# A change to a kernel

A Trainium2 kernel in Tile for eight cores. Each change is traced through the code before it is run; then its result is given, and at the end why.

## The inputs

From the reference program:

~~~python
kernel_name = 'mk_xattn_ffn_d2_seqx_r4_950988'
~~~

The reference program's inputs, by name, type and shape, before any split over the cores:

~~~text
x: bfloat16 [2, 1024, 256]
ctx_768: bfloat16 [2, 64, 192]
L0_xattn_Wq: bfloat16 [256, 256]
L0_xattn_bq: bfloat16 [256]
L0_xattn_Wk: bfloat16 [192, 256]
L0_xattn_bk: bfloat16 [256]
L0_xattn_Wv: bfloat16 [192, 256]
L0_xattn_bv: bfloat16 [256]
L0_xattn_W1: bfloat16 [256, 512]
L0_xattn_b1: bfloat16 [512]
L0_xattn_W2: bfloat16 [512, 256]
L0_xattn_b2: bfloat16 [256]
L0_ffn_wi: bfloat16 [1024, 256]
L0_ffn_bi: bfloat16 [1024]
L0_ffn_wo: bfloat16 [256, 1024]
L0_ffn_bo: bfloat16 [256]
L0_ffn_lora_A: bfloat16 [8, 16, 256]
L0_ffn_lora_B: bfloat16 [8, 1024, 16]
L0_ffn_gate_w: bfloat16 [8, 256]
L0_ffn_gate_b: bfloat16 [8]
L1_xattn_Wq: bfloat16 [256, 256]
L1_xattn_bq: bfloat16 [256]
L1_xattn_Wk: bfloat16 [192, 256]
L1_xattn_bk: bfloat16 [256]
L1_xattn_Wv: bfloat16 [192, 256]
L1_xattn_bv: bfloat16 [256]
L1_ffn_weight: bfloat16 [256, 256]
L1_ffn_disha: bfloat16 [64, 256]
~~~

## The kernel

This version passes the check below.

~~~python
import concourse.tile as tile
from concourse import mybir
import concourse.bass as bass
from concourse.libnrt import PhysicalAddress, get_dma_mask_from_physical, logical_to_physical_core_id
ACTF = mybir.ActivationFunctionType
ALU = mybir.AluOpType
AX = mybir.AxisListType
BF = mybir.dt.bfloat16
F32 = mybir.dt.float32
EPS = 1e-5
ORDER = (
    "xcp.0.1.s mx.0.0 v0 v0c.s S.0.1 qm.1 qc.1.s mx.0.1 sc_.0.0 sc_.0.1 mT.0 mTc.0.v ws wsub.v S.1.0 mx.1.0 S.1.1 pr.0.0 "
    "ex.0.0 pr.0.1 pa sc_.1.1 ex.0.1 mx.1.1 mT.1 pv.0 mTc.1.v rd_.0 o_.0 pac.s pb sc_.1.0 pr.1.0 otr.0 ex.1.0 pbc.v pr.1.1 "
    "ex.1.1 wem oc.0.v h.0.0 h.0.1 wec.v sndA sndB hr.0.0.v hr.0.1.s pv.1 rd_.1 o_.1 kv kvc yb.0 y.0 x1c.0.s otr.1 oc.1.v "
    "yb.1 bn.1.0 xtr.1.0 xcp.1.0.v h.1.0 ag_.1.0 rstd.1.0 h.1.1 g.0 im.0.0 hr.1.0.s sdt.0 hr.1.1.v gl.0 ta.0 im.0.1 tb.0.0 "
    "y.1 sdc.0.s ib.0.0 ib.0.1 x1c.1.s tb.0.1 vsa.0.g vse.0 xtr.1.1 ltr.0 bn.1.1 ag_.1.1 rstd.1.1 am xcp.1.1.v lc.0.s vsb.0 "
    "g.1 gl.1 ta.1 tb.1.0 im.1.1 il.0.0.0 tb.1.1 vsa.1.g as_ r1.0.0.s sdt.1 asb il.0.1.0 r1.0.1.s im.1.0 il.0.0.1 ltr.1 "
    "il.0.1.1 sdc.1.v ib.1.0 zb.0 vse.1 r2.0.0 lc.1.s il.1.0.0 r1.1.0.s r2.0.1 z.0.0 z.0.1 il.1.1.0 ib.1.1 vsb.1 il.1.0.1 "
    "x2_.0 bn.2.0 r1.1.1.s cm r2.1.0 xb.0 cc_.s xtr.2.0 il.1.1.1 vt xcp.2.0.s ag_.2.0 rstd.2.0 r2.1.1 zb.1 sm.0 sa.0 se.0 "
    "z.1.0 z.1.1 wm.0 x2_.1 bn.2.1 vcm ag_.2.1 vtc.s pn.0.g xtr.2.1 vcc.s wu.2 xcp.2.1.v ptr.0 ptc.0.v sm.1 rstd.2.1 sa.1 "
    "se.1 om.0 wu.4 bn.3.0 x3c.0.s xb.1 ag_.3.0 rstd.3.0 pn.1.v ptr.1 ptc.1.v res_.0 wm.1 om.1 bn.3.1 ag_.3.1 rstd.3.1 "
    "x3c.1.v res_.1 wu.1 wu.3 wu.0 wu.5 "
)
def input_shard_spec():
    eight = ("core_a", "core_b", "hbm")
    return {
        "x": ("core_a", ("core_b", "hbm"), None),
        "ctx_768": ("core_a", None, None),
        "L0_ffn_wi": (eight, None),
        "L0_ffn_wo": (None, eight),
        "L0_ffn_lora_A": (eight, None, None),
        "L0_ffn_lora_B": (None, eight, None),
        "L0_ffn_gate_w": (eight, None),
        "L1_ffn_weight": (eight, None),
        "L1_ffn_disha": (None, eight),
        "L1_xattn_Wq": (eight, None),
    }
def kernel(tc, ins, outs):
    nc = tc.nc
    out = outs[0]
    sy, sc, gp, ve = nc.sync, nc.scalar, nc.gpsimd, nc.vector
    with (
        tc.sbuf_pool(name="const", bufs=1) as cp,
        tc.sbuf_pool(name="work", bufs=1) as wp,
        tc.psum_pool(name="ps", bufs=1) as pp,
    ):
        pid = nc.sync.partition_id()
        wallA = wp.tile([128, 8, 290], BF, name="wallA")
        wallB = wp.tile([128, 8, 512], BF, name="wallB")
        every = [wp.tile([128, 8, 256], BF, name="every%d" % t) for t in range(2)]
        pieces = ((0, 0, 64), (0, 64, 128), (1, 0, 48), (1, 48, 96), (1, 96, 128))
        with tc.collective(replica_groups=[list(range(8))], shared_outs=[e[:] for e in every] + [wallA[:], wallB[:]], sems=len(pieces) + 2) as cc:
            with tc.manual_schedule(engines=None):
                res = body(tc, ins, cp, wp, pp, cc, wallA, wallB)
            for arm in tc.SwitchCoreId([mybir.EngineType.Pool], n=128):
                rank = arm.logical % 8
                if rank == 0:
                    cc.wait_entry_barrier(synchronizes=[e[:] for e in every])
                    for sem, (t, lo, hi) in zip(cc.sems[2:], pieces):
                        cc.wait_inc(sem, 3 * 16 + 4 * 8, acquire=[every[t][lo:hi]])
                    continue
                pa = PhysicalAddress.from_phys(logical_to_physical_core_id(arm.logical - rank, arm.node_id_4), node_id=arm.node_id_4)
                mask = get_dma_mask_from_physical(arm.pa.phys, pa.phys)
                for sem, (t, lo, hi) in zip(cc.sems[2:], pieces):
                    cc.remote_dma(every[t][lo:hi, rank, :], res[t][lo:hi, :], remote_sem=sem, pid=pa.pnc, routing_id=pa.rid, dma_engine_mask=mask)
        with tc.If(pid == 0):
            outv = out.rearrange("b (q t p) d -> t p (b q) d", p=128, t=2)
            for t, lo, hi in pieces:
                if lo == 0:
                    sy.dma_start(out=outv[t][:, 0, :], in_=res[t][:])
                sy.dma_start(out=outv[t][lo:hi, 1:8, :], in_=every[t][lo:hi, 1:8, :])
def body(tc, ins, cp, wp, pp, cc, wallA, wallB):
    nc = tc.nc
    sy, sc, gp, ve = nc.sync, nc.scalar, nc.gpsimd, nc.vector
    sc.preload_act_table_set("natural_log_exp_and_others")
    def wide():
        return pp.tile([128, 512], F32, name="wide", tag="wide", bufs=4)
    def rot():
        return pp.tile([128, 512], F32, name="rot", tag="rot", bufs=4)
    def trp():
        return pp.tile([128, 8, 128], BF, name="trp", tag="rot", bufs=4)
    def load(eng, shape, src, name):
        t = cp.tile(shape, BF, name=name)
        eng.dma_start(out=t[:], in_=src if isinstance(src, bass.AP) else src[:, :])
        return t
    def mm(o, l, r, start, stop):
        nc.tensor.matmul(o, lhsT=l, rhs=r, start=start, stop=stop)
    def macc(o, l, r, start=False):
        nc.tensor.matmul(o, lhsT=l, rhs=r, start=start, stop=True, skip_group_check=True)
    def flat(ap):
        return ap.rearrange("p a b -> p (a b)")
    def flat2(t):
        return t[:].rearrange("p j i d -> p (j i d)")
    def copy(eng, o, i):
        if eng is sc:
            sc.copy(out=o, in_=i)
        else:
            eng.tensor_copy(o, i)
    def zero(eng, ap):
        eng.memset(ap.bitcast(F32), 0.0)
    ident = cp.tile([128, 128], BF, name="ident")
    zero(ve, ident[:])
    gp.affine_select(out=ident[:], in_=ident[:], compare_op=ALU.not_equal, fill=1.0, base=0, pattern=[[-1, 128]], channel_multiplier=1)
    def tr(o, i):
        k = i.shape[0]
        nc.tensor.transpose(o, i, ident[0:k, 0:k])
    x_sb = cp.tile([128, 2, 256], BF, name="x_sb")
    sy.dma_start(out=x_sb[:, 0, :], in_=ins["x"][0][0:128, :])
    ctx = load(sc, [64, 192], ins["ctx_768"][0], "ctx")
    wk = load(sy, [96, 2, 256], ins["L0_xattn_Wk"].rearrange("(c p) h -> p c h", p=96), "wk")
    sy.dma_start(out=x_sb[:, 1, :], in_=ins["x"][0][128:256, :])
    row = {}
    def rowtile(eng, names):
        t = cp.tile([128, sum(n for _, n in names)], BF, name="rows_" + names[0][0])
        zero(eng, t[:])
        o = 0
        for k, n in names:
            row[k] = t[:, o:o + n]
            o += n
    def rowload(eng, k, full, n):
        eng.dma_start(out=row[k][0:1, :], in_=ins[full].rearrange("(o d) -> o d", o=1))
    ones = cp.tile([128, 256], BF, name="ones")
    ve.memset(ones[:, 0:128], 1.0)
    rowtile(ve, [("bk", 256), ("bq", 256)])
    rowtile(ve, [("bv", 256)])
    rowload(sc, "bk", "L0_xattn_bk", 256)
    wq = load(sy, [128, 2, 256], ins["L0_xattn_Wq"].rearrange("(c p) h -> p c h", p=128), "wq")
    wis = load(sy, [128, 256], ins["L0_ffn_wi"], "wis")
    las = cp.tile([17, 256], BF, name="las")
    sy.dma_start(out=las[0:16, :], in_=ins["L0_ffn_lora_A"][0])
    sy.dma_start(out=las[16:17, :], in_=ins["L0_ffn_gate_w"][:, :])
    wv = load(sy, [96, 2, 256], ins["L0_xattn_Wv"].rearrange("(c p) h -> p c h", p=96), "wv")
    b1c, b1f = cp.tile([128, 4], BF, name="b1c"), cp.tile([128, 4], F32, name="b1f")
    wgt = load(sy, [32, 256], ins["L1_ffn_weight"], "wgt")
    wos = load(sy, [128, 2, 128], ins["L0_ffn_wo"].rearrange("(c p) f -> p c f", p=128), "wos")
    lbs = load(sy, [128, 8, 16], ins["L0_ffn_lora_B"].rearrange("e p r -> p e r"), "lbs")
    dis = cp.tile([128, 32], BF, name="dis")
    zero(gp, dis[:])
    sy.dma_start(out=dis[0:64, :], in_=ins["L1_ffn_disha"][:, :])
    wq1 = cp.tile([128, 256], BF, name="wq1")
    zero(gp, wq1[:])
    sy.dma_start(out=wq1[0:32, :], in_=ins["L1_xattn_Wq"][:, :])
    w1 = load(sy, [128, 2, 512], ins["L0_xattn_W1"].rearrange("(c p) h -> p c h", p=128), "w1")
    w2 = load(sy, [128, 4, 256], ins["L0_xattn_W2"].rearrange("(c p) h -> p c h", p=128), "w2")
    sy.dma_start(out=b1c[:], in_=ins["L0_xattn_b1"].rearrange("(f p) -> p f", p=128))
    bkv = cp.tile([128, 3, 2], BF, name="bkv")
    sy.dma_start(out=bkv[:, 0, :], in_=ins["L1_xattn_bk"].rearrange("(j p) -> p j", p=128))
    wk1 = load(sy, [96, 2, 256], ins["L1_xattn_Wk"].rearrange("(c p) h -> p c h", p=96), "wk1")
    sy.dma_start(out=bkv[:, 1, :], in_=ins["L1_xattn_bv"].rearrange("(j p) -> p j", p=128))
    wv1 = load(sy, [96, 2, 256], ins["L1_xattn_Wv"].rearrange("(c p) h -> p c h", p=96), "wv1")
    sy.dma_start(out=bkv[:, 2, :], in_=ins["L1_xattn_bq"].rearrange("(j p) -> p j", p=128))
    gbr = cp.tile([128, 8], BF, name="gbr")
    sy.dma_start(out=gbr[:], in_=ins["L0_ffn_gate_b"].rearrange("(o d) -> o d", o=1).to_broadcast([128, 8]))
    cpow = cp.tile([128, 2], F32, name="cpow")
    epst = cp.tile([128, 1], F32, name="epst")
    ve.memset(epst[:], EPS)
    vaug = cp.tile([128, 8, 34], BF, name="vaug")
    zero(ve, flat(vaug[:]))
    ve.memset(vaug[0:64, :, 32:33], 1.0)
    ve.memset(vaug[64:128, :, 33:34], 1.0)
    rowtile(ve, [("bi", 1024)])
    kmask = cp.tile([128, 8], BF, name="kmask")
    ve.tensor_reduce(out=kmask[:], in_=ident[:].rearrange("p (h d) -> p h d", d=16), axis=AX.X, op=ALU.max)
    sel = cp.tile([128, 16, 64], BF, name="sel")
    sc.copy(out=sel[:], in_=ident[:, 0:16].unsqueeze(2).to_broadcast([128, 16, 64]))
    wtile = wide()
    def warm(k, n=128):
        for _ in range(k):
            mm(wtile[:, 0:n], ones[:, 0:128], ident[:, 0:n], True, True)
    ctxT = cp.tile([96, 2, 2, 64], BF, name="ctxT")
    kblk = [cp.tile([128, 8, 64], BF, name="kblk%d" % j) for j in range(2)]
    kT = cp.tile([128, 2, 64], BF, name="kT")
    def ctx_t():
        ps = trp()
        for c in range(2):
            tr(ps[0:96, c, 0:64], ctx[:, c * 96:(c + 1) * 96])
        copy(sc, ctxT[:], ps[0:96, 0:2, 0:64].unsqueeze(2).to_broadcast([96, 2, 2, 64]))
    kps = {}
    def key_bias():
        kps[0] = rot()
        for j in range(2):
            macc(kps[0][:, j * 64:(j + 1) * 64], row["bk"][:, j * 128:(j + 1) * 128], ones[:, 0:64], j == 0)
    def key_mm():
        for j in range(2):
            for c in range(2):
                macc(kps[0][:, j * 64:(j + 1) * 64], wk[:, c, j * 128:(j + 1) * 128], ctxT[:, c, 0, :])
        sc.mul(out=flat(kT[:]), in_=kps[0][:, 0:128], mul=0.25)
    def k_blk(j, eng):
        eng.tensor_tensor(out=kblk[j][:], in0=kT[:, j, :].unsqueeze(1).to_broadcast([128, 8, 64]), in1=kmask[:].unsqueeze(2).to_broadcast([128, 8, 64]), op=ALU.mult)
    def two(shape, name, dt=BF):
        return [wp.tile(shape, dt, name="%s_%d" % (name, t)) for t in range(2)]
    xn0 = two([128, 256], "xn0")
    xT0, xT1, xT2 = (two([128, 2, 128], n) for n in ("xT0", "xT1", "xT2"))
    qT, nm, nmT = two([128, 2, 128], "qT"), two([128, 128], "nm"), two([128, 128], "nmT")
    for t in range(2):
        zero(ve, nmT[t][:])
    sd, sdT = two([128, 128], "sd"), two([128, 128], "sdT")
    P = two([128, 8, 128], "P")
    rd, o_sb, oT = two([128, 8, 2], "rd", F32), two([128, 8, 2, 16], "o"), two([128, 2, 128], "oT")
    hT = [two([128, 2, 128], "hT%d" % t) for t in range(2)]
    x1, x2, x3, res = (two([128, 256], n) for n in ("x1", "x2", "x3", "res"))
    st, ag, rs = ([two(s, n + str(i), F32) for i in range(4)] for s, n in (([128, 6], "st"), ([128, 2], "ag"), ([128, 1], "rs")))
    m8, d8, e8, vs = two([128, 8], "m8", F32), two([128, 8], "d8", F32), two([128, 11], "e8", F32), two([128, 1], "vs", F32)
    gate = two([128, 8], "gate", F32)
    ix, ixf = two([128, 8], "ix", mybir.dt.uint32), two([128, 2], "ixf", F32)
    tm, tmT = two([128, 2, 128], "tm"), two([128, 2, 128], "tmT")
    H1, H = ([two([128, 4, 128], n + str(i)) for i in range(2)] for n in ("H1", "H"))
    s1, n1, p1, pT = two([128, 64], "s1", F32), two([128, 3], "n1", F32), two([128, 64], "p1", F32), two([128, 128], "pT")
    ln, pn1 = two([128, 1], "ln", F32), two([128, 128], "pn1")
    steps = {}
    def step(fn):
        steps[fn.__name__] = fn
        return fn
    ps = {}
    def tr_into(tag, key, srcs, alloc=None):
        ps[key] = (alloc or trp)()
        for c, src in enumerate(srcs):
            tr(ps[key][0:src.shape[1], c, 0:src.shape[0]], src)
    def halves(ap):
        return [ap[:, c * 128:(c + 1) * 128] for c in range(2)]
    def ln_rstd(i, t):
        sc.activation(out=ln[t][:], in_=ag[i][t][:, 1:2], func=ACTF.Ln, bias=epst[:])
        sc.activation(out=rs[i][t][:], in_=ln[t][:], func=ACTF.Exp, scale=-0.5)
    def normed(i, t, src, xn):
        ve.tensor_scalar(out=xn[t][:], in0=src, scalar1=ag[i][t][:, 0:1], scalar2=rs[i][t][:], op0=ALU.subtract, op1=ALU.mult)
    def XS(i, t):
        return x_sb[:, t, :] if i == 0 else ps["o", t][:, 0:256] if i == 3 else (x1, x2)[i - 1][t][:]
    XN, XT = {0: xn0}, {0: xT0, 1: xT1, 2: xT2}
    @step
    def bn(e, i, t):
        ve.bn_stats(out=st[i][t][:], in_=XS(i, t))
    @step
    def ag_(e, i, t):
        ve.bn_aggr(out=ag[i][t][:], in_=st[i][t][:])
    @step
    def rstd(e, i, t):
        if e is gp:
            gp.tensor_tensor(out=ln[t][:], in0=ag[i][t][:, 1:2], in1=epst[:], op=ALU.add)
            gp.tensor_tensor(out=rs[i][t][:], in0=ln[t][:], in1=cpow[:, 1:2], op=ALU.pow)
        else:
            ln_rstd(i, t)
        if i == 1:
            sc.activation(out=sd[t][:, 0:1], in_=ln[t][:], func=ACTF.Exp, scale=0.5)
    @step
    def sdt(e, t):
        tr_into("rot", ("sd", t), [sd[t][:]])
    @step
    def sdc(e, t):
        copy(e, sdT[t][0:1, :], ps["sd", t][0:1, 0, :])
    @step
    def norm(e, i, t):
        normed(i, t, XS(i, t), XN[i])
    @step
    def xtr(e, i, t):
        tr_into("rot", ("xt", i, t), halves((xn0, x1, x2)[i][t][:]))
    @step
    def xcp(e, i, t):
        copy(e, XT[i][t][:], ps["xt", i, t][:, 0:2, :])
    @step
    def qb(e, t):
        p = ps["q", t] = rot()
        for j in range(2):
            macc(p[:, j * 128:(j + 1) * 128], row["bq"][:, j * 128:(j + 1) * 128], ones[:, 0:128], j == 0)
    @step
    def qm(e, t):
        for j in range(2):
            for c in range(2):
                macc(ps["q", t][:, j * 128:(j + 1) * 128], wq[:, c, j * 128:(j + 1) * 128], xT0[t][:, c, :])
    @step
    def qc(e, t):
        copy(e, flat(qT[t][:]), ps["q", t][:, 0:256])
    @step
    def S(e, t, j):
        p = ps["S", t, j] = wide()
        mm(p[:], qT[t][:, j, :], flat(kblk[j][:]), True, True)
    @step
    def mx(e, t, j):
        ve.tensor_reduce(out=nm[t][:, j * 8:(j + 1) * 8], in_=ps["S", t, j][:].rearrange("p (h k) -> p h k", k=64), axis=AX.X, op=ALU.max, negate=True)
    @step
    def mT(e, t):
        tr_into("rot", ("mT", t), [nm[t][:]])
    @step
    def mTc(e, t):
        copy(e, nmT[t][0:16, :], ps["mT", t][0:16, 0, :])
    @step
    def sc_(e, t, j):
        p = ps["sT", t, j] = wide()
        for a in range(4):
            macc(p[:, a * 128:(a + 1) * 128], flat(kblk[j][:, 2 * a:2 * a + 2, :]), qT[t][:, j, :], a == 0)
    @step
    def pr(e, t, j):
        for a in range(4):
            jp = j * 4 + a
            macc(ps["sT", t, j][:, a * 128:(a + 1) * 128], flat(sel[:, 2 * jp:2 * jp + 2, :]), nmT[t][:])
    @step
    def ex(e, t, j):
        sc.activation(out=flat(P[t][:, 4 * j:4 * j + 4, :]), in_=ps["sT", t, j][:], func=ACTF.Exp)
    @step
    def pv(e, t):
        p = ps["pv", t] = rot()
        for jp in range(8):
            mm(p[:, jp * 34:(jp + 1) * 34], P[t][:, jp, :], vaug[:, jp, :], True, True)
    @step
    def rd_(e, t):
        ve.reciprocal(out=rd[t][:], in_=ps["pv", t][:, 0:272].rearrange("p (j c) -> p j c", c=34)[:, :, 32:34])
    @step
    def o_(e, t):
        v = ps["pv", t][:, 0:272].rearrange("p (j c) -> p j c", c=34)
        ve.tensor_tensor(out=o_sb[t][:], in0=v[:, :, 0:32].rearrange("p j (i d) -> p j i d", i=2), in1=rd[t][:].unsqueeze(3).to_broadcast([128, 8, 2, 16]), op=ALU.mult)
    @step
    def otr(e, t):
        tr_into("rot", ("ot", t), halves(flat2(o_sb[t])))
    @step
    def oc(e, t):
        copy(e, oT[t][:], ps["ot", t][:, 0:2, :])
    @step
    def h(e, t, k):
        ps["h", t, k] = wide()
        for f in range(2):
            for c in range(2):
                macc(ps["h", t, k][:, f * 128:(f + 1) * 128], w1[:, c, (2 * k + f) * 128:(2 * k + f + 1) * 128], oT[t][:, c, :], f == 0 and c == 0)
    def relu(e, o, i):
        if e is sc:
            sc.activation(out=o, in_=i, func=ACTF.Relu)
        else:
            ve.tensor_scalar(out=o, in0=i, scalar1=0.0, scalar2=None, op0=ALU.max)
    @step
    def hr(e, t, k):
        for f in (2 * k, 2 * k + 1):
            o, i = hT[t][k][:, f % 2, :], ps["h", t, k][:, (f % 2) * 128:(f % 2 + 1) * 128]
            if e is sc:
                sc.activation(out=o, in_=i, func=ACTF.Relu, bias=b1f[:, f:f + 1])
            else:
                ve.tensor_scalar(out=o, in0=i, scalar1=b1f[:, f:f + 1], scalar2=0.0, op0=ALU.add, op1=ALU.max)
    @step
    def yb(e, t):
        p = ps["y", t] = rot()
        mm(p[:, 0:256], ones[:, 0:128], row["b2"], True, False)
        mm(p[:, 0:256], ident[:], x_sb[:, t, :], False, False)
    @step
    def y(e, t):
        for f in range(4):
            mm(ps["y", t][:, 0:256], hT[t][f // 2][:, f % 2, :], w2[:, f, :], False, f == 3)
    @step
    def x1c(e, t):
        copy(e, x1[t][:], ps["y", t][:, 0:256])
    def g3(t):
        return ps["g", t][:, 0:136].rearrange("p (e r) -> p e r", r=17)
    @step
    def g(e, t):
        ps["g", t] = rot()
        for c in range(2):
            macc(g3(t), xT1[t][:, c, :], wallA[:, :, 256 + c * 17:256 + (c + 1) * 17], c == 0)
    @step
    def gl(e, t):
        ve.scalar_tensor_tensor(out=gate[t][:], in0=g3(t)[:, :, 16], scalar=rs[1][t][:], in1=gbr[:], op0=ALU.mult, op1=ALU.add)
    @step
    def ta(e, t):
        ve.max(out=m8[t][:], in_=gate[t][:])
        ve.max_index(out=ix[t][:], in_max=m8[t][:], in_values=gate[t][:])
        ve.tensor_copy(ixf[t][:], ix[t][:, 0:2])
    @step
    def tb(e, t, k):
        ve.scalar_tensor_tensor(out=tm[t][:, k, :].rearrange("p (e r) -> p e r", r=16), in0=eio[:], scalar=ixf[t][:, k:k + 1], in1=g3(t)[:, :, 0:16], op0=ALU.is_equal, op1=ALU.mult)
    @step
    def vsa(e, t):
        e.tensor_scalar(out=d8[t][:], in0=m8[t][:], scalar1=m8[t][:, 0:1], scalar2=None, op0=ALU.subtract)
    @step
    def vse(e, t):
        sc.activation(out=e8[t][:, 0:8], in_=d8[t][:], func=ACTF.Exp, accum_out=e8[t][:, 8:9])
    @step
    def vsb(e, t):
        ve.reciprocal(out=e8[t][:, 9:10], in_=e8[t][:, 8:9])
        ve.tensor_scalar(out=e8[t][:, 10:11], in0=e8[t][:, 0:1], scalar1=e8[t][:, 1:2], scalar2=e8[t][:, 9:10], op0=ALU.add, op1=ALU.mult)
        ve.tensor_tensor(out=vs[t][:], in0=e8[t][:, 10:11], in1=rs[1][t][:], op=ALU.mult)
    @step
    def ltr(e, t):
        p = ps["lt", t] = rot()
        macc(p[:, 0:128], tm[t][:, 0, :], ident[:], True)
        macc(p[:, 128:256], tm[t][:, 1, :], ident[:])
        macc(p[:, 128:256], tm[t][:, 0, :], nident[:])
    @step
    def lc(e, t):
        copy(e, flat(tmT[t][:]), ps["lt", t][:, 0:256])
    @step
    def im(e, t, b):
        p = ps["i", t, b] = wide()
        for i in range(4):
            for c in range(2):
                macc(p[:, i * 128:(i + 1) * 128], wallA[:, 4 * b + i, c * 128:(c + 1) * 128], xT1[t][:, c, :], i == 0 and c == 0)
    @step
    def ib(e, t, b):
        for i in range(4):
            f = 4 * b + i
            macc(ps["i", t, b][:, i * 128:(i + 1) * 128], row["bi"][:, f * 128:(f + 1) * 128], sdT[t][:])
    @step
    def il(e, t, b, k):
        for i in range(4):
            macc(ps["i", t, b][:, i * 128:(i + 1) * 128], wallB[:, 4 * b + i, 0:128], tmT[t][:, k, :])
    @step
    def r1(e, t, b):
        relu(e, flat(H1[b][t][:]), ps["i", t, b][:])
    @step
    def r2(e, t, b):
        ve.scalar_tensor_tensor(out=flat(H[b][t][:]), in0=ps["i", t, b][:], scalar=0.0, in1=flat(H1[b][t][:]), op0=ALU.max, op1=ALU.add)
    @step
    def zb(e, t):
        p = ps["z", t] = rot()
        mm(p[:, 0:256], sdT[t][:], row["bo"], True, False)
    @step
    def z(e, t, b):
        for i in range(4):
            mm(ps["z", t][:, 0:256], H[b][t][:, i, :], wallB[:, 4 * b + i, 256:512], False, b == 1 and i == 3)
    @step
    def x2_(e, t):
        ve.scalar_tensor_tensor(out=x2[t][:], in0=ps["z", t][:, 0:256], scalar=vs[t][:], in1=x1[t][:], op0=ALU.mult, op1=ALU.add)
    @step
    def sm(e, t):
        p = ps["s", t] = rot()
        for c in range(2):
            mm(p[:, 0:64], xT2[t][:, c, :], a1[:, c, :], c == 0, c == 1)
    @step
    def sa(e, t):
        ve.scalar_tensor_tensor(out=s1[t][:], in0=ps["s", t][:, 0:64], scalar=rs[2][t][:], in1=c1[:], op0=ALU.mult, op1=ALU.add)
        ve.tensor_reduce(out=n1[t][:, 0:1], in_=s1[t][:], axis=AX.X, op=ALU.max, negate=True)
    @step
    def se(e, t):
        sc.activation(out=p1[t][:], in_=s1[t][:], func=ACTF.Exp, bias=n1[t][:, 0:1], accum_out=n1[t][:, 1:2])
    @step
    def pn(e, t):
        if e is gp:
            gp.tensor_tensor(out=n1[t][:, 2:3], in0=n1[t][:, 1:2], in1=cpow[:, 0:1], op=ALU.pow)
            gp.tensor_tensor(out=pn1[t][:, 0:64], in0=p1[t][:], in1=n1[t][:, 2:3].to_broadcast([128, 64]), op=ALU.mult)
        else:
            ve.reciprocal(out=n1[t][:, 2:3], in_=n1[t][:, 1:2])
            ve.tensor_scalar(out=pn1[t][:, 0:64], in0=p1[t][:], scalar1=n1[t][:, 2:3], scalar2=None, op0=ALU.mult)
    @step
    def ptr(e, t):
        tr_into("rot", ("p", t), [pn1[t][:]])
    @step
    def ptc(e, t):
        copy(e, pT[t][0:64, :], ps["p", t][0:64, 0, :])
    @step
    def xb(e, t):
        p = ps["o", t] = wide()
        macc(p[:, 0:256], ident[:], x2[t][:], True)
    @step
    def wm(e, t):
        for c in range(2):
            macc(ps["o", t][:, 256:512], xT2[t][:, c, :], weff(c))
    @step
    def om(e, t):
        macc(ps["o", t][:], pT[t][:], vcat[:])
    @step
    def x3c(e, t):
        copy(e, x3[t][:], ps["o", t][:, 0:256])
    @step
    def res_(e, t):
        ve.scalar_tensor_tensor(out=res[t][:], in0=ps["o", t][:, 256:512], scalar=rs[3][t][:], in1=x3[t][:], op0=ALU.mult, op1=ALU.add)
    @step
    def wu(e, k):
        p = wide()
        mm(p[:], ones[:, 0:128], flat(sel[:, 0:8, :]), True, True)
    @step
    def v0(e):
        p = ps["v0"] = rot()
        macc(p[:, 0:256], ones[:, 0:128], row["bv"], True)
        for c in range(2):
            macc(p[:, 0:256], flat(ctxT[:, c]), wv[:, c, :])
    @step
    def v0c(e):
        v4 = ps["v0"][:, 0:256].rearrange("p (j i d) -> p j i d", i=2, d=16)
        copy(e, vaug[0:64, :, 0:16], v4[0:64, :, 0, :])
        copy(e, vaug[64:128, :, 16:32], v4[64:128, :, 1, :])
    mineA = cp.tile([128, 290], BF, name="mineA")
    mineB = cp.tile([128, 512], BF, name="mineB")
    def weff(c):
        return wallB[:, :, 128 + c * 32:128 + (c + 1) * 32]
    wmean = cp.tile([128, 2], F32, name="wmean")
    wjunk2 = cp.tile([128, 256], BF, name="wjunk2")
    wic, lac = cp.tile([128, 256], BF, name="wic"), cp.tile([128, 256], BF, name="lac")
    @step
    def iw(e):
        sc.activation(out=wjunk2[:], in_=wis[:], func=ACTF.Copy, scale=1.0 / 256, accum_out=wmean[:, 0:1])
    @step
    def lw(e):
        sc.activation(out=wjunk2[0:17, :], in_=las[:], func=ACTF.Copy, scale=1.0 / 256, accum_out=wmean[0:17, 1:2])
    @step
    def iwb(e):
        e.tensor_scalar(out=wic[:], in0=wis[:], scalar1=wmean[:, 0:1], scalar2=None, op0=ALU.subtract)
    @step
    def lwb(e):
        e.tensor_scalar(out=lac[0:17, :], in0=las[:], scalar1=wmean[0:17, 1:2], scalar2=None, op0=ALU.subtract)
    @step
    def pa(e):
        tr_into("rot", "pa", halves(wic[:]) + halves(lac[:]))
    @step
    def pac(e):
        copy(e, mineA[:, 0:256], flat(ps["pa"][:, 0:2, :]))
        copy(e, mineA[:, 256:290].rearrange("p (c r) -> p c r", r=17), ps["pa"][:, 2:4, 0:17])
    def gather(wall, mine, sem, pattern="R p f -> S p R f"):
        inc = cc.remote_dma_broadcast_einops(wall[:], mine[:], remote_sem=sem, repeat=pattern)
        cc.wait_inc(sem, inc, acquire=[wall[:]])
    @step
    def sndA(e):
        gather(wallA, mineA, cc.sems[0])
        gp.tensor_copy(b1f[:], b1c[:])
        gp.iota(eio[:], pattern=[[1, 8], [0, 16]], base=0, channel_multiplier=0, allow_small_or_imprecise_dtypes=True)
        gp.tensor_scalar(out=nident[:], in0=ident[:], scalar1=-1.0, scalar2=None, op0=ALU.mult)
        for t in range(2):
            zero(gp, sdT[t][:])
            zero(gp, sd[t][:])
        zero(gp, flat(k1T[:]))
        zero(gp, flat(v1T[:]))
        zero(gp, vcat[64:128, :])
        gp.memset(cpow[:, 0:1], -1.0)
        gp.memset(cpow[:, 1:2], -0.5)
    @step
    def sndB(e):
        gather(wallB, mineB, cc.sems[1])
        gp.tensor_scalar(out=row["bo"][0:1, :], in0=row["bo"][0:1, :], scalar1=2.0, scalar2=None, op0=ALU.mult)
        zero(gp, aT[64:128, :])
        for t in range(2):
            zero(gp, pT[t][64:128, :])
            zero(gp, pn1[t][:])
    @step
    def pb(e):
        tr_into("rot", "pb", [wos[:, 0, :], wos[:, 1, :], flat(lbs[:])] + halves(wq1[:]))
    @step
    def pbc(e):
        copy(e, mineB[:, 256:512], flat(ps["pb"][:, 0:2, :]))
        copy(e, mineB[:, 0:128], ps["pb"][:, 2, :])
        copy(e, mineB[:, 192:256].rearrange("p (j r) -> p j r", r=32), ps["pb"][:, 3:5, 0:32])
    wsum = cp.tile([32, 1], F32, name="wsum")
    wjunk = cp.tile([32, 256], BF, name="wjunk")
    wcn = cp.tile([128, 256], BF, name="wcn")
    k1T = cp.tile([128, 2, 128], BF, name="k1T")
    v1T = cp.tile([128, 2, 128], BF, name="v1T")
    vcat = cp.tile([128, 512], BF, name="vcat")
    aT = cp.tile([128, 256], BF, name="aT")
    ajunk = cp.tile([64, 256], BF, name="ajunk")
    asum = cp.tile([64, 1], F32, name="asum")
    a1 = cp.tile([128, 2, 64], BF, name="a1")
    c1 = cp.tile([128, 64], F32, name="c1")
    @step
    def ws(e):
        sc.activation(out=wjunk[:], in_=wgt[:], func=ACTF.Copy, scale=1.0 / 256, accum_out=wsum[:])
    @step
    def wsub(e):
        e.tensor_scalar(out=wcn[0:32, :], in0=wgt[:], scalar1=wsum[:], scalar2=None, op0=ALU.subtract)
    @step
    def wem(e):
        p = ps["we"] = rot()
        for c in range(2):
            macc(p[:, c * 32:(c + 1) * 32], wcn[:, c * 128:(c + 1) * 128], ident[:, 0:32], c == 0)
        for c in range(2):
            macc(p[:, c * 32:(c + 1) * 32], flat(rep[:]), dis[:])
    @step
    def wec(e):
        copy(e, mineB[:, 128:192], ps["we"][:, 0:64])
    @step
    def kv(e):
        p = ps["kv"] = rot()
        for j in range(2):
            for c in range(2):
                macc(p[:, j * 64:(j + 1) * 64], wk1[:, c, j * 128:(j + 1) * 128], ctxT[:, c, 0, :], j == 0 and c == 0)
                macc(p[:, 128 + j * 64:128 + (j + 1) * 64], wv1[:, c, j * 128:(j + 1) * 128], ctxT[:, c, 0, :])
    @step
    def kvc(e):
        for i, o in enumerate((k1T, v1T)):
            ve.tensor_tensor(out=o[:, :, 0:64], in0=ps["kv"][:, i * 128:(i + 1) * 128].rearrange("p (j k) -> p j k", j=2), in1=bkv[:, i, :].unsqueeze(2).to_broadcast([128, 2, 64]), op=ALU.add)
    @step
    def vt(e):
        tr_into("rot", "vt", [v1T[:, c, :] for c in range(2)])
    @step
    def vtc(e):
        copy(e, vcat[0:64, 0:256], flat(ps["vt"][0:64, 0:2, :]))
    @step
    def vcm(e):
        p = ps["vc"] = rot()
        for c in range(2):
            mm(p[:, 0:256], v1T[:, c, :], weff(c), c == 0, c == 1)
    @step
    def vcc(e):
        copy(e, vcat[0:64, 256:512], ps["vc"][0:64, 0:256])
    @step
    def am(e):
        p = ps["a"] = rot()
        for j in range(2):
            macc(p[:, 256:320], bkv[:, 2, j:j + 1].to_broadcast([128, 128]), k1T[:, j, 0:64], j == 0)
        for j in range(2):
            macc(p[:, 0:256], k1T[:, j, :], wallB[:, :, 192 + j * 32:192 + (j + 1) * 32])
    @step
    def as_(e):
        sc.activation(out=ajunk[:], in_=ps["a"][0:64, 0:256], func=ACTF.Copy, scale=1.0 / 256, accum_out=asum[:])
    @step
    def asb(e):
        ve.tensor_scalar(out=aT[0:64, :], in0=ps["a"][0:64, 0:256], scalar1=asum[:], scalar2=None, op0=ALU.subtract)
        ve.tensor_copy(c1[:], ps["a"][:, 256:320])
    @step
    def cm(e):
        tr_into("rot", "cm", halves(aT[:]))
    @step
    def cc_(e):
        copy(e, a1[:], ps["cm"][:, 0:2, 0:64])
    def run(order):
        for word in order.split():
            name, *args = word.split(".")
            eng = {"v": ve, "s": sc, "g": gp}.get(args[-1] if args else None)
            if eng:
                args = args[:-1]
            steps[name](eng, *map(int, args))
    eio = cp.tile([128, 8, 16], F32, name="eio")
    rep = cp.tile([128, 2, 64], BF, name="rep")
    nident = cp.tile([128, 128], BF, name="nident")
    rowtile(ve, [("bo", 256)])
    warm(12)
    run("bn.0.0 ag_.0.0 rstd.0.0")
    rowtile(ve, [("b2", 256)])
    for k, full, n in (("bq", "L0_xattn_bq", 256), ("bv", "L0_xattn_bv", 256), ("b2", "L0_xattn_b2", 256)):
        rowload(gp, k, full, n)
    rowload(sy, "bi", "L0_ffn_bi", 1024)
    rowload(sy, "bo", "L0_ffn_bo", 256)
    ctx_t()
    warm(3)
    key_bias()
    warm(1)
    key_mm()
    run("norm.0.0 bn.0.1 xtr.0.0 xcp.0.0.v ag_.0.1 rstd.0.1 qb.0")
    warm(2)
    k_blk(0, ve)
    k_blk(1, gp)
    for t in range(2):
        zero(gp, nm[t][:])
    zero(gp, lac[:])
    zero(gp, wcn[:])
    run("norm.0.1 qm.0 qc.0.s qb.1 S.0.0 xtr.0.1")
    run("iw lw iwb.g lwb.g")
    gp.memset(rep[0:64], -1.0 / 64)
    zero(gp, flat(rep[64:128]))
    gp.affine_select(out=rep[0:64], in_=rep[0:64], compare_op=ALU.not_equal, fill=63.0 / 64, base=0, pattern=[[0, 2], [-1, 64]], channel_multiplier=1)
    run(ORDER)
    return res
~~~

## The check

Each version is built for the chip and then run in the instruction-level simulator with its race detector on. The run must end, and the outputs must be finite and agree with the reference within bounds. A version can fail by a data race, a semaphore race, a deadlock, NaN or inf, wrong values, a read of memory that it has not written, or a refusal by the build. The simulator fills memory that was never written with NaN and refuses most reads of bytes that still belong to an earlier tile. Tile gives a tile its slot at its first write; tiles of one tag take their slots in the order in which the code first writes them, while other ready work may be reordered; a deadlock over slots is found when the kernel is built.

## Change 1, to the kernel above

~~~diff
--- before.py
+++ after.py
@@ -9,17 +9,17 @@
 F32 = mybir.dt.float32
 EPS = 1e-5
 ORDER = (
-    "xcp.0.1.s mx.0.0 v0 v0c.s S.0.1 qm.1 qc.1.s mx.0.1 sc_.0.0 sc_.0.1 mT.0 mTc.0.v ws wsub.v S.1.0 mx.1.0 S.1.1 pr.0.0 "
-    "ex.0.0 pr.0.1 pa sc_.1.1 ex.0.1 mx.1.1 mT.1 pv.0 mTc.1.v rd_.0 o_.0 pac.s pb sc_.1.0 pr.1.0 otr.0 ex.1.0 pbc.v pr.1.1 "
-    "ex.1.1 wem oc.0.v h.0.0 h.0.1 wec.v sndA sndB hr.0.0.v hr.0.1.s pv.1 rd_.1 o_.1 kv kvc yb.0 y.0 x1c.0.s otr.1 oc.1.v "
-    "yb.1 bn.1.0 xtr.1.0 xcp.1.0.v h.1.0 ag_.1.0 rstd.1.0 h.1.1 g.0 im.0.0 hr.1.0.s sdt.0 hr.1.1.v gl.0 ta.0 im.0.1 tb.0.0 "
-    "y.1 sdc.0.s ib.0.0 ib.0.1 x1c.1.s tb.0.1 vsa.0.g vse.0 xtr.1.1 ltr.0 bn.1.1 ag_.1.1 rstd.1.1 am xcp.1.1.v lc.0.s vsb.0 "
-    "g.1 gl.1 ta.1 tb.1.0 im.1.1 il.0.0.0 tb.1.1 vsa.1.g as_ r1.0.0.s sdt.1 asb il.0.1.0 r1.0.1.s im.1.0 il.0.0.1 ltr.1 "
-    "il.0.1.1 sdc.1.v ib.1.0 zb.0 vse.1 r2.0.0 lc.1.s il.1.0.0 r1.1.0.s r2.0.1 z.0.0 z.0.1 il.1.1.0 ib.1.1 vsb.1 il.1.0.1 "
-    "x2_.0 bn.2.0 r1.1.1.s cm r2.1.0 xb.0 cc_.s xtr.2.0 il.1.1.1 vt xcp.2.0.s ag_.2.0 rstd.2.0 r2.1.1 zb.1 sm.0 sa.0 se.0 "
-    "z.1.0 z.1.1 wm.0 x2_.1 bn.2.1 vcm ag_.2.1 vtc.s pn.0.g xtr.2.1 vcc.s wu.2 xcp.2.1.v ptr.0 ptc.0.v sm.1 rstd.2.1 sa.1 "
-    "se.1 om.0 wu.4 bn.3.0 x3c.0.s xb.1 ag_.3.0 rstd.3.0 pn.1.v ptr.1 ptc.1.v res_.0 wm.1 om.1 bn.3.1 ag_.3.1 rstd.3.1 "
-    "x3c.1.v res_.1 wu.1 wu.3 wu.0 wu.5 "
+    "xcp.0.1.s S.0.1 v0 mx.0.0 qm.1 ws mx.0.1 sc_.0.1 sc_.0.0 wsub mT.0 qc.1.s S.1.1 mTc.0.v pr.0.1 ex.0.1 S.1.0 pr.0.0 v0c.v "
+    "mx.1.1 mx.1.0 ex.0.0 pb pbc.v pa sc_.1.0 pac.s pv.0 mT.1 mTc.1.s sndA sc_.1.1 rd_.0 wem wec.s pr.1.0 o_.0 otr.0 kv "
+    "pr.1.1 sndB ex.1.0 oc.0.v h.0.1 ex.1.1 h.0.0 hr.0.0.s kvc vt pv.1 hr.0.1.v yb.0 y.0 vtc.v rd_.1 o_.1 otr.1 oc.1.v "
+    "x1c.0.s bn.1.0 yb.1 xtr.1.0 h.1.0 hr.1.0.s xcp.1.0.v h.1.1 im.0.0 g.0 ag_.1.0 hr.1.1.v y.1 rstd.1.0 sdt.0 sdc.0.s im.0.1 "
+    "gl.0 ta.0 tb.0.1 vsa.0.g ib.0.1 x1c.1.s bn.1.1 ag_.1.1 xtr.1.1 xcp.1.1.s ltr.0 lc.0.v am tb.0.0 ib.0.0 rstd.1.1 g.1 gl.1 "
+    "ta.1 vsa.1.g il.0.0.0 im.1.1 vse.0 as_ sdt.1 asb r1.0.0.s tb.1.0 sdc.1.s tb.1.1 il.0.1.0 r1.0.1.s zb.0 il.0.0.1 r2.0.0 "
+    "im.1.0 il.0.1.1 ltr.1 vse.1 ib.1.0 lc.1.s r2.0.1 z.0.0 vsb.0 il.1.0.0 r1.1.0.s z.0.1 il.1.1.0 ib.1.1 vsb.1 r1.1.1.s "
+    "il.1.0.1 x2_.0 xtr.2.0 bn.2.0 cm cc_.s zb.1 r2.1.0 il.1.1.1 ag_.2.0 xcp.2.0.s r2.1.1 rstd.2.0 sm.0 z.1.0 z.1.1 sa.0 se.0 "
+    "x2_.1 bn.2.1 wu.3 ag_.2.1 vcm pn.0.g vcc.s xtr.2.1 xcp.2.1.v wu.0 rstd.2.1 wu.1 ptr.0 xb.0 sm.1 wm.0 ptc.0.v om.0 sa.1 "
+    "se.1 bn.3.0 ag_.3.0 rstd.3.0 pn.1.v xb.1 wm.1 wu.2 ptr.1 ptc.1.v x3c.0.s wu.4 res_.0 om.1 bn.3.1 ag_.3.1 x3c.1.v wu.5 "
+    "rstd.3.1 res_.1 "
 )
 def input_shard_spec():
     eight = ("core_a", "core_b", "hbm")
@@ -547,7 +547,7 @@
         sc.activation(out=wjunk[:], in_=wgt[:], func=ACTF.Copy, scale=1.0 / 256, accum_out=wsum[:])
     @step
     def wsub(e):
-        e.tensor_scalar(out=wcn[0:32, :], in0=wgt[:], scalar1=wsum[:], scalar2=None, op0=ALU.subtract)
+        ve.tensor_scalar(out=wcn[0:32, :], in0=wgt[:], scalar1=wsum[:], scalar2=None, op0=ALU.subtract)
     @step
     def wem(e):
         p = ps["we"] = rot()
@@ -628,10 +628,10 @@
     key_mm()
     run("norm.0.0 bn.0.1 xtr.0.0 xcp.0.0.v ag_.0.1 rstd.0.1 qb.0")
     warm(2)
+    for t in range(2):
+        zero(gp, nm[t][:])
     k_blk(0, ve)
     k_blk(1, gp)
-    for t in range(2):
-        zero(gp, nm[t][:])
     zero(gp, lac[:])
     zero(gp, wcn[:])
     run("norm.0.1 qm.0 qc.0.s qb.1 S.0.0 xtr.0.1")
~~~

### Trace

1. The diff, hunk by hunk.
 - Hunk 1 replaces the whole of `ORDER`. It touches the order of every step, hence the PSUM tags `wide` and `rot` (4 slots each), the sends `sndA` and `sndB`, and all producer and consumer pairs in `work`. Engine suffixes also change: `v0c.v`, `mTc.1.s`, `wec.s`, `xcp.1.1.s`, `lc.0.v`, `sdc.1.s`, and others.
 - Hunk 2 makes `wsub` use `ve` directly, on `wcn[0:32]`, `wgt` and `wsum`.
 - Hunk 3 moves the zeroing of `nm[0]` and `nm[1]` on `gp` ahead of `k_blk(0, ve)` and `k_blk(1, gp)`.

2. Hunk 3. Does anything touch `nm` before the zeroing? The first writer is `mx.0.0` in `ORDER`, and the first reader is `mT.0`. Both come after `zero(gp, nm[t][:])`. `kblk` does not depend on `nm`. The move only delays `k_blk(1, gp)`, whose first reader `S.0.1` still comes later in the code.

3. Hunk 2. The word is now `wsub` with no suffix, so `eng` is None, and `e.tensor_scalar` would have failed on it. The line is now `ve.tensor_scalar(...)`, so None is never used. `ws` precedes it and writes `wsum`; `zero(gp, wcn[:])` precedes both. This closes. Other words without a suffix must likewise name functions that call nothing on `e`: `tb`, `gl`, `rstd`, `as_`, `kvc` and `asb` all name `ve` or `sc` themselves. `vsa`, which uses `e`, appears as `vsa.0.g` and `vsa.1.g`.

4. Slots of `wide` in the first part. On entry `S.0.0` is live. `S.0.1` makes two. `mx.0.0` and `mx.0.1` free both. `sc_.0.1` and `sc_.0.0` make two, and `S.1.1` three. `ex.0.1` frees one, `S.1.0` makes three again, and `mx.1.1`, `mx.1.0` and `ex.0.0` empty the tag. The maximum is three of four, so no first write waits on a later release.

5. Slots of `rot` in the same part. On entry `q.1` and `xt.0.1` are live. `xcp.0.1.s` frees one; `v0` and `mT.0` bring the count to three. `qc.1.s`, `mTc.0.v` and `v0c.v` empty it. `pb` is released by `pbc.v` and `pa` by `pac.s`. `pv.0` with `mT.1`, and then `pv.0` with `wem`, make two. `ot.0` with `kv` make two; `vt`, `pv.1` and `y.0` make three. Nothing reaches five.

6. The sends. Is `mineA` complete before `sndA`? `pa pac.s` stand before it. Is `mineB` complete before `sndB`? `pbc.v` writes columns 0:128, 192:256 and 256:512, and `wec.s` writes 128:192; both come earlier than `sndB`. `sndA` now stands apart from `sndB`, but every core sends A before it waits for A, and between the two no printed step needs B. `kvc` needs the zeroed `k1T` and `v1T` from `sndA`, which is earlier in the code; `hr.0.0.s` needs `b1f`, also from `sndA`. No cyclic wait appears.

7. The middle of the order, where producers moved. `xcp.1.0.v` precedes `im.0.0` and `g.0`; `rstd.1.0` precedes `sdt.0`; `sdc.0.s` precedes `ib.0.1`. `gl.0 ta.0` give `ixf[0]`. Then the order reads:
 `gl.0 ta.0 tb.0.1 vsa.0.g ib.0.1 x1c.1.s bn.1.1 ag_.1.1 xtr.1.1 xcp.1.1.s ltr.0 lc.0.v am tb.0.0 ib.0.0`.
 Only `tb.0.1` stands before `ltr.0`; `tb.0.0` stands after `lc.0.v`.

8. Which bytes does that leave unwritten? `tb` writes `out=tm[t][:, k, :]`, so `tb.0.1` writes only `tm[0][:, 1, :]`, elements 128 to 255 of each partition. `tm` comes from `two([128, 2, 128], "tm")` and has no other writer: the zeroing loops cover `nmT`, `nm`, `sdT`, `sd`, `pT` and `pn1`, not `tm`. Now `ltr.0` runs `macc(p[:, 0:128], tm[t][:, 0, :], ident[:], True)` and then `macc(p[:, 128:256], tm[t][:, 0, :], nident[:])`. Both read elements 0 to 127, which nothing has written.

9. Could the dependency tracking bring `tb.0.0` forward? It follows the code's order: a read traced before a write becomes a write-after-read edge, so `tb.0.0` is held until `ltr.0` has read. Reordering of ready work cannot move it ahead of `ltr.0`. Nor is there a loop that writes `tm[0]` on an earlier trip; each word of `ORDER` runs once. The tile does have a slot, through `tb.0.1`, so the build sees an allocated tile and the read reaches the simulator. `tm_0` has a name of its own in a `bufs=1` pool, so its bytes are fresh memory filled with NaN.

10. What would follow? The NaN enters both halves of `ps["lt", 0]`: the first through `tm[0][:, 0, :]`, the second through the `nident` product. `lc.0.v` carries them to `tmT[0]`, and `il.0.0.0` adds them into the inner bank. The offending read itself comes first. The other tile is sound: `tb.1.0` and `tb.1.1` both precede `ltr.1`.

11. The rest, briefly. `g.0` stays live to `tb.0.0`, with `am` making two in `rot`; `a`, `g.1` and `sd.1` make three. `wide` holds `i.0.0`, `i.0.1` and `i.1.1`, at most three. `r1.0.0.s` follows `il.0.0.0` and precedes `il.0.0.1`; `r1.1.1.s` follows `ib.1.1` and `il.1.1.0`. `zb.1` follows `sdc.1.s`; `vsb.0` precedes `x2_.0`. `vtc.v` and `vcc.s` precede `om.0`, and `rstd.3.1` precedes `res_.1`. Neither a deadlock over slots nor another missing producer shows up.

12. Weighing. The slots hold, the sends are ordered, and the engine changes found are legal. One fault is certain on every schedule: `ltr.0` reads `tm[0][:, 0, :]` before `tb.0.0` writes it. The tracked edge fixes that order, so it is no race. NaN in the results would be its consequence, but the first thing met is the read of never-written memory. The forecast is a failure by that read.

Verdict before the run: it reads memory that it has not written, or goes out of bounds (chance of passing: 3 in 100).

### Result

The version read memory that it had not written, or went out of bounds.

~~~text
concourse.bass_interp.WorkerFailure: Worker process crashed during simulation: 1 (exit code 1), 2 (exit code 1), 3 (exit code 1), 4 (exit code 1), 5 (exit code 1), 6 (exit code 1), 7 (exit code 1), 8 (exit code 1)
Worker 1 raised RuntimeError: Attempt to read data for sbuf tensor tm_0_268 (id: 120) accessed memory that's uninitialized
(The other workers' errors are in this exception's `raised`, and on stderr.)
~~~

## Trying a fix

Step 8 of the trace already found this fault. The message's `tm_0_268` is `tm[0]`: `ltr.0` reads its `[:, 0, :]` half, whose sole writer `tb.0.0` stands later in `ORDER`. A repair must place `tb.0.0` after `ta.0` and before `ltr.0`; beside `tb.0.1`, both inputs are ready.

~~~diff
--- before.py
+++ after.py
@@ -14,5 +14,5 @@
     "pr.1.1 sndB ex.1.0 oc.0.v h.0.1 ex.1.1 h.0.0 hr.0.0.s kvc vt pv.1 hr.0.1.v yb.0 y.0 vtc.v rd_.1 o_.1 otr.1 oc.1.v "
     "x1c.0.s bn.1.0 yb.1 xtr.1.0 h.1.0 hr.1.0.s xcp.1.0.v h.1.1 im.0.0 g.0 ag_.1.0 hr.1.1.v y.1 rstd.1.0 sdt.0 sdc.0.s im.0.1 "
-    "gl.0 ta.0 tb.0.1 vsa.0.g ib.0.1 x1c.1.s bn.1.1 ag_.1.1 xtr.1.1 xcp.1.1.s ltr.0 lc.0.v am tb.0.0 ib.0.0 rstd.1.1 g.1 gl.1 "
+    "gl.0 ta.0 tb.0.1 tb.0.0 vsa.0.g ib.0.1 x1c.1.s bn.1.1 ag_.1.1 xtr.1.1 xcp.1.1.s ltr.0 lc.0.v am ib.0.0 rstd.1.1 g.1 gl.1 "
     "ta.1 vsa.1.g il.0.0.0 im.1.1 vse.0 as_ sdt.1 asb r1.0.0.s tb.1.0 sdc.1.s tb.1.1 il.0.1.0 r1.0.1.s zb.0 il.0.0.1 r2.0.0 "
     "im.1.0 il.0.1.1 ltr.1 vse.1 ib.1.0 lc.1.s r2.0.1 z.0.0 vsb.0 il.1.0.0 r1.1.0.s z.0.1 il.1.1.0 ib.1.1 vsb.1 r1.1.1.s "
~~~

Both halves of `tm[0]` are now written before `ltr.0` reads them, as `tm[1]` already was. `g.0` and `ta.0` precede both writers. The `rot` tile of `g.0` has its last read earlier, so its slot is held no longer than before and no count rises. A recount of the remaining producers, including `vtc.v`, `vcc.s`, `cc_.s` and the `il` and `r1` pairs, shows no second fault. The remaining risk is an ordering fault that the early stop hid. Chance of passing: 93 in 100.

The patched version passed the check.

The pass confirms that `tb.0.0` before `ltr.0` removes the read of unwritten memory, and that nothing behind it fails the check; it was not run on a chip. The patch cures the fault, moves one word and gives up only its later place. The words "both inputs are ready" before the patch miscount: `tb` reads three operands, `eio`, `ixf` and `g3(t)`, all written by then.

## Why change 1 failed

The rule is the check's own: a plain matmul such as those of `ltr.0` may not read memory not yet written, and a write to one slice of a tile does not cover another. In the passing kernel `tb.0.0` and `tb.0.1` both come before `ltr.0`, and that order was the only protection.

A chip would be harmed too (not run): whatever bytes lay in the unwritten half would pass through `lc.0.v` into both halves of `tmT[0]`, and through `il` into the inner sums.

The trace in hindsight. The forecast was right, and by the right cause. Steps 7, 8 and 9 decide it and hold: the order of the words, the unwritten half, and the closed escape through reordering. The failing run settled that `tm_0` had a slot and that nothing stopped the run earlier; the build had accepted the whole order. It could not test what depends on `ltr.0`. The patched version did: it ran to the end with the rest of the new `ORDER`, `wsub` on `ve` and the earlier zeroing of `nm` in place, which bears out step 11's finding of no other missing producer.

To carry over. When a reordering moves steps that each write a slice of one tile, check for every reader that all the slices it reads are written before it, not merely that the tile has been written once.
